# A change to a kernel

A Trainium2 kernel in raw Bass. Each change is traced through the code before it is run; then its result is given, and at the end why.

## The inputs

The reference program's inputs, by name, type and shape:

~~~text
L0_attn_u: float32 [2, 512, 256]
L0_attn_in_proj_kernel: float32 [256, 1288]
L0_attn_conv1d_weight: float32 [768, 4]
L0_attn_conv1d_bias: float32 [768]
L0_attn_dt_bias: float32 [8]
L0_attn_A_log: float32 [8]
L0_attn_D: float32 [8]
L0_attn_norm_weight: float32 [512]
L0_attn_out_proj_kernel: float32 [512, 256]
L0_ffn_in_gamma: float32 [256]
L0_ffn_in_beta: float32 [256]
L0_ffn_agg_w: float32 [256, 256]
L0_ffn_agg_b: float32 [256]
L0_ffn_pn_gamma: float32 [256]
L0_ffn_pn_beta: float32 [256]
L0_ffn_d1_w: float32 [256, 1024]
L0_ffn_d1_b: float32 [1024]
L0_ffn_d2_w: float32 [1024, 256]
L0_ffn_d2_b: float32 [256]
L0_ffn_bc_w: float32 [256, 256]
L0_ffn_bc_b: float32 [256]
L0_ffn_gate_w: float32 [256, 256]
L0_ffn_gate_b: float32 [256]
L0_ffn_out_gamma: float32 [256]
L0_ffn_out_beta: float32 [256]
~~~

## The kernel

This version passes the check below. Parts that the changes do not touch are left out, as marked.

~~~python
from contextlib import ExitStack
import concourse.bass as bass
from concourse import mybir
F32 = mybir.dt.float32
BF16 = mybir.dt.bfloat16
F32R = mybir.dt.float32r
AX = mybir.AxisListType
ALU = mybir.AluOpType
ACT = mybir.ActivationFunctionType
P = 128
def macaron_program(nc: bass.Bass, a, out):
    NB, L, D = a["u"].shape
    KT = D // P
    NT = NB * L // P
    NC = L // P
    DI, CW = a["out_proj"].shape[0], a["conv_w"].shape[1]
    NH = a["D"].shape[0]
    HD = DI // NH
    CD = a["conv_w"].shape[0]
    CT = CD // P
    XT = DI // P
    H = a["d1_w"].shape[1]
    HT = H // P
    STEPS = 4
    PAIRS = NT // 2
    LAST = [NC * (b + 1) - 1 for b in range(NB)]
    ORDER = [3, 0, 7, 1, 2, 4, 5, 6]
    EPS_LN, EPS_FFN = 1e-5, 1e-6
    with ExitStack() as ctx:
        def sb(name, shape, dt=F32):
            return ctx.enter_context(nc.sbuf_tensor(name, shape, dt))
        def sem(name):
            return ctx.enter_context(nc.semaphore(name))
        banks = [ctx.enter_context(nc.psum_tensor(f"bank{i}", [P, 512], F32)) for i in (0, 1)]
        seg_ps = ctx.enter_context(nc.psum_tensor("seg_ps", [P, 1024], F32))
        banks += [seg_ps[:, 0:512], seg_ps[:, 512:1024]]
        banks += [ctx.enter_context(nc.psum_tensor(f"bank{i}", [P, 512], F32)) for i in (4, 5, 6, 7)]
        bank = [x[:, :] for x in banks]
        x_sb = [sb(f"x{n}", [P, NT, D]) for n in range(3)]
        x_sb.append(x_sb[0])
        xn = sb("xn", [P, NT, D])
        NI = a["in_proj"].shape[1]
        with ExitStack() as in_proj_only:
# ... lines 44 to 56 stand in the diff
        tri = sb("tri", [P, P])
        below = sb("below", [P, P], BF16)
        quarter = sb("quarter", [P, 9])
        q_all, q_plus, q_high, q_hi = [quarter[:, n:n + 1] for n in range(5, 9)]
        head_of_row = sb("head_of_row", [P, NH])
        tile_of_row = sb("tile_of_row", [P, 4])
        row_tiles = sb("row_tiles", [P, 16])
        ones_r = sb("ones_r", [P, P], F32R)
        mhalf = sb("mhalf", [P, 1])
        w_out = sb("w_out", [P, XT, D])
        w_gate = sb("w_gate", [P, KT, D])
        w_agg = sb("w_agg", [P, KT, D])
        w_bc = sb("w_bc", [P, KT, D])
        w_d1 = sb("w_d1", [P, 3, KT, H], BF16)
        w_d2 = sb("w_d2", [P, 3, HT, D], BF16)
        conv_w = sb("conv_w", [P, CT, CW])
        gate_b_parts = sb("gate_b_parts", [P, D], F32R)
        gam = sb("gam", [P, D])
        bet = sb("bet", [P, D])
        head_par = sb("head_par", [P, 3, NH])
        ROWS = [[("in_gamma", KT), ("in_beta", KT), ("agg_b", KT), ("pn_gamma", KT), ("pn_beta", KT)],
                [("d2_b", KT), ("d1_b", HT), ("norm_w", XT), ("conv_b", CT)]]
        row_at, n_rows = {}, [0, 0]
        for g, group in enumerate(ROWS):
            for name, n in group:
                row_at[name] = (g, n_rows[g], n)
                n_rows[g] += n
        rows = [yd[0:n_rows[g], 0, g * P:(g + 1) * P] for g in range(2)]
        xl = yd[0:NB * KT, 0, 2 * P:3 * P]
        cols = [sb(f"cols{g}", [P, n_rows[g]]) for g in range(2)]
        def col(name):
            g, at, n = row_at[name]
            return cols[g][:, at:at + n]
        OTHERS = [i for i in range(NT) if i not in LAST]
        PAIR = [[2 * g, 2 * g + 1] for g in range(PAIRS)]
        LN = [("in", PAIR[g], EPS_LN) for g in range(PAIRS)]
        LN_ORDER = [("out", 0), ("out", 1), ("mamba", 0), ("mamba", 1), ("out", 2), ("out", 3), ("mamba", 2), ("mamba", 3),
            ("in2", 0), ("in2", 1), ("in2", 2), ("in2", 3), ("in2", 4), ("in2", 5), ("out2", 0), ("in2", 6),
            ("in2", 7), ("out2", 1), ("out2", 2), ("out2", 3)]
        OUT1, MAMBA, IN2, OUT2 = {}, {}, {}, {}
        for kind, g in LN_ORDER:
            {"out": OUT1, "mamba": MAMBA, "in2": IN2, "out2": OUT2}[kind][g] = len(LN)
            LN.append({"out": ("out", PAIR[g % PAIRS], EPS_FFN), "mamba": ("mamba", PAIR[g % PAIRS], EPS_LN), "in2": ("in", [ORDER[g]], EPS_LN),
                       "out2": ("out", ORDER[2 * (g % PAIRS):2 * (g % PAIRS) + 2], EPS_FFN)}[kind])
        LN_TILES = [g[1] for g in LN]
        LN_EPS = [g[2] for g in LN]
        bn_before = [sum(len(t) for t in LN_TILES[:k]) for k in range(len(LN_TILES) + 1)]
        bn = sb("bn", [P, bn_before[-1], 6])
        mv = sb("mv", [P, bn_before[-1], 2])
        ve = sb("ve", [P, bn_before[-1]])
        rstd = sb("rstd", [P, bn_before[-1]])
        nb = sb("nb", [P, NT])
        nb_in = sb("nb_in", [P, NT])
        last_ve = sb("last_ve", [P, NB])
        last_rstd = sb("last_rstd", [P, NB])
        xnn = sb("xnn", [P, NB, D])
        sz = sb("sz", [P, NT, DI])
        sg, o = sz[:, :, 0:D], sz[:, :, D:2 * D]
        xcol = sb("xcol", [P, KT, NB])
        xc_col = sb("xc_col", [P, KT, NB])
        xsq = sb("xsq", [P, KT, NB])
        xg = sb("xg", [P, KT, NB + 1])
        c0 = sb("c0", [P, KT])
        th = sb("th", [P, NB, KT, NB])
        T = sb("T", [P, KT, 7, NB])
        Hh = sb("Hh", [P, HT, 3, NB])
        d2b = sb("d2b", [P, KT, 3, NB])
        def high(t):
            return t.bitcast(BF16)[:, :, :, 1::2]
        T_high, H_high, d2b_high = high(T[:, :, :, :]), high(Hh[:, :, :, :]), high(d2b[:, :, :, :])
# ... lines 127 to 132 stand in the diff
        rs = sb("rs", [P, NB])
        gW = sb("gW", [P, HT])
        c1 = sb("c1", [P, HT])
        c1_half = sb("c1_half", [P, HT])
        gWm = sb("gWm", [P, HT, NB])
        hc = sb("hc", [P, HT, NB])
        hs = sb("hs", [P, HT, NB])
        hb = sb("hb", [P, HT, NB])
        warm = sb("warm", [P, 1])
        bc_b_parts = sb("bc_b_parts", [P, D], F32R)
        cv = sb("cv", [P, 3, L])
        flat_cv = cv[:, :, :].rearrange("p t n -> p (t n)")
        uT = flat_cv[:, 0:2 * DI].rearrange("p (s t n) -> p s t n", s=2, n=P)
        usq = flat_cv[:, 2 * DI:3 * DI]
        xc = sb("xc", [P, CT, NB * L])
        flat_xc = xc[:, :, :].rearrange("p t n -> p (t n)")
        raw = [flat_xc[:, q * KT * H // 2:(q + 1) * KT * H // 2] for q in range(4)]
        xnT1 = flat_xc[:, 2 * KT * H:2 * KT * H + KT * NT * P].rearrange("p (t n) -> p t n", t=KT)
        AT_IN, AT_MEAN, AT_VAR, AT_DOWN, HW = 0, 8, 24, 32, 8
        def part(q, c):
            w = (w_d1, w_d2)[q // 2][:, c, :, :].rearrange("p t n -> p (t n)")
            n = KT * H // 2
            return w[:, q % 2 * n:(q % 2 + 1) * n]
        N64 = NT * NH
        dtv = sb("dtv", [P, NT, NH])
        dtn = sb("dtn", [P, NT, NH])
        dte = sb("dte", [P, NT, NH])
        dtl = sb("dtl", [P, NT, NH])
        dt = sb("dt", [P, NT, NH])
        ea = sb("ea", [P, NH])
        dA = sb("dA", [P, NT, NH])
        cs = sb("cs", [P, NT, NH])
        tot = dte
        ecs = sb("ecs", [P, NT, NH])
        dec = sb("dec", [P, NT, NH])
        rest, erest = dtn, dtl
        wd = sb("wd", [P, NT, NH])
        QT = NT // 2
        cs_hi = sb("cs_hi", [P, 2, P], F32R)
        cs_rows = sb("cs_rows", [P, 2, P])
        seg_mov = sb("seg_mov", [P, 2, NH, P], F32R)
        E_Sd = sb("E_Sd", [P, 2 * NH * P + 2 * DI])
        E_first = E_Sd[:, 0:2 * NH * P].rearrange("p (j h l) -> p j h l", j=2, h=NH)
        Sd = E_Sd[:, 2 * NH * P:].rearrange("p (j n) -> p j n", j=2)
        raw_in = E_Sd[:, 0:KT * NI].rearrange("p (t n) -> p t n", t=KT)
        E_BUFFERS = 6
        def E(p):
            j = p % E_BUFFERS
            return E_first[:, j, :, :] if j < 2 else E_more[:, j - 2, :, :]
        after = sb("after", [P, P])
        Bt = sb("Bt", [P, 2, P])
        cs4 = Bt
        rows_gate_b = Bt[0:2, :, :].rearrange("o a p -> o (a p)")
        rows_bc_b = yd[0:2, 1, 0:D]
        bc_b_low = yd[0:2, 1, D:2 * D]
        xt = sb("xt", [P, NT, DI])
        w_rest = [xt[:, 2 * q:2 * q + 2, :].rearrange("p t n -> p (t n)") for q in range(4)]
        xw = sb("xw", [P, 2, DI])
        XDT_ORDER = [0, 1, 2, 4, 3, 5, 6, 7]
        S_first = x_sb[0][:, :, :].rearrange("p t n -> p (t n)").rearrange("p (s n) -> p s n", n=DI)
        ss = sb("ss", [P, NT])
        se = sb("se", [P, NT])
        sr = sb("sr", [P, NT])
        ld_xl, ld_agg, ld_gate, ld_bc, ld_aff, ld_head, ld_in, ld_conv, ld_out = map(
            sem, "ld_xl ld_agg ld_gate ld_bc ld_aff ld_head ld_in ld_conv ld_out".split())
        ld_rows = [sem(f"ld_rows{g}") for g in range(2)]
        ld_x = [sem(f"ld_x{b}") for b in range(NB)]
        ld_d = [sem(n) for n in ("ld_d1_first", "ld_d1_second", "ld_d2_first", "ld_d2_second")]
        consts_zeroed, consts_done, gamma_ready, beta_ready, out_scaled = map(
            sem, "consts_zeroed consts_done gamma_ready beta_ready out_scaled".split())
        rows_T, cols_ready = map(sem, "rows_T cols_ready".split())
        bn_done, ag_done, ve_done, rstd_done, nb_done, nb_in_done, xn_first, xn_mamba, xn2_done, xnn_done = map(
            sem, "bn_done ag_done ve_done rstd_done nb_done nb_in_done xn_first xn_mamba xn2_done xnn_done".split())
        last_ve_done, last_rstd_done = map(sem, "last_ve_done last_rstd_done".split())
        xnT_ps, xnT_done, gate_ps, sg_done = map(sem, "xnT_ps xnT_done gate_ps sg_done".split())
        w_in_hi, w_in_lo, xnT_hi, xnT_lo = map(sem, "w_in_hi w_in_lo xnT_hi xnT_lo".split())
        xnT2_ps, xnT2_done, gate2_ps, sg2_done = map(sem, "xnT2_ps xnT2_done gate2_ps sg2_done".split())
        w_hi, w_left, w_mid, w_lo = map(sem, "w_hi w_left w_mid w_lo".split())
        centre_done, d2b_done, warm_done = map(sem, "centre_done d2b_done warm_done".split())
        xl_ps, xl_done, beta_in_done, xg_done = map(sem, "xl_ps xl_done beta_in_done xg_done".split())
# ... lines 213 to 240 left out
        def every_partition(v):
            return as_row(v).to_broadcast([P, v.shape[0]])
        def all_of(n):
            return 16 * n
        STATES = [i for i in range(NT) if i % NC < NC - 1]
        Z_ORDER = [3, 0, 7, 1, 2, 4, 5, 6]
        def state(i):
            n = STATES.index(i)
            return S_first[:, n, :] if n < NT // 2 else S_more[:, n - NT // 2, :]
# ... lines 250 to 268 left out
        def _(sp):
# ... lines 270 to 278 left out
            for h in range(2):
                rows_of = a["d2_w"][h * H // 2:(h + 1) * H // 2, :]
                sp.dma_start(raw[2 + h].rearrange("p (t n) -> p t n", n=D), rows_of.rearrange("(t p) n -> p t n", p=P)).then_inc(ld_d[2 + h], 16)
            for b in range(NB):
                sp.dma_start(x_sb[0][:, NC * b:NC * (b + 1), :], x_tiles[:, NC * b:NC * (b + 1), :]).then_inc(ld_x[b], 16)
            sp.dma_start(rows_gate_b, as_row(a["gate_b"]).to_broadcast([2, D])).then_inc(ld_gate, 16)
            sp.dma_start(gam[:, :], every_partition(a["out_gamma"])).then_inc(ld_aff, 16)
            sp.dma_start(bet[:, :], every_partition(a["out_beta"])).then_inc(ld_aff, 16)
            for n, name in enumerate(("dt_bias", "A_log", "D")):
# ... lines 288 to 290 left out
            sp.dma_start(rows_bc_b, as_row(a["bc_b"]).to_broadcast([2, D])).then_inc(ld_bc, 16)
            sp.dma_start(w_bc[:, :, :], a["bc_w"].rearrange("(t p) n -> p t n", p=P)).then_inc(ld_bc, 16)
            sp.dma_start(raw_in, a["in_proj"].rearrange("(t p) n -> p t n", p=P)).then_inc(ld_in, 16)
            sp.dma_start(w_out[:, :, :], a["out_proj"].rearrange("(t p) n -> p t n", p=P)).then_inc(ld_out, 16)
            for p, i in enumerate(ORDER):
                sp.wait_ge(x_done, NT + p + 1)
                sp.dma_start(out_tiles[:, i, :], x_sb[3][:, i, :]).then_inc(stored, 16)
            sp.wait_ge(stored, all_of(NT))
        @block.gpsimd
        def _(pool):
            for t, v in ((ident, 0.0), (ones, 1.0), (avg, 1.0 / D), (tri, 1.0), (after, 1.0), (mhalf, -0.5)):
# ... lines 302 to 304 left out
            pool.memset(T[:, :, 3, :], 1.0).then_inc(rows_zeroed, 1)
# ... lines 306 to 312 left out
            def inv_root(dst, src, n):
                return pool.tensor_tensor(dst, src, mhalf[:, 0:1].to_broadcast([P, n]), ALU.pow)
# ... lines 315 to 321 left out
            def add_beta(x, part):
                pool.wait_ge(beta_ready, 1)
                pool.tensor_tensor(x[:, part, :], x[:, part, :],
                                   bet[:, :].unsqueeze(1).to_broadcast([P, part.stop - part.start, D]), ALU.add).then_inc(xb_done, 1)
# ... lines 326 to 341 left out
            def seg_moving(g):
                pool.wait_ge(row_of, 8)
                pool.wait_ge(cs_rows_done, 5)
                pool.tensor_tensor(seg_mov[:, g, :, :], cs_rows[:, g, :].unsqueeze(1).to_broadcast([P, NH, P]),
                                   head_of_row[:, :].unsqueeze(2).to_broadcast([P, NH, P]), ALU.mult).then_inc(mov_done, 1)
            def seg_stationary(g):
                pool.wait_ge(z_ps, NT)
                pool.wait_ge(proj_ps, NB * CT)
                pool.wait_ge(cs_rows_done, 5)
                pool.tensor_tensor(seg_stat[:, QT * g:QT * (g + 1), :], cs_hi[:, g, :].bitcast(F32).unsqueeze(1).to_broadcast([P, QT, P]),
                                   tile_of_row[:, :].unsqueeze(2).to_broadcast([P, QT, P]), ALU.mult).then_inc(stat_done, 1)
            def per_head(dst, src, w):
                return pool.tensor_tensor(dst.rearrange("p (h q) -> p h q", h=NH), src.rearrange("p (h q) -> p h q", h=NH),
                                          w.unsqueeze(2).to_broadcast([P, NH, HD]), ALU.mult)
            def x_scaled(i):
                pool.wait_ge(xt_done, i + 1)
                pool.tensor_tensor(by_channel_head(x_by_D(i)), xt[:, i, :].rearrange("p (t a q) -> p t a q", t=XT, q=HD),
                                   head_par[:, 2, :].rearrange("p (t a) -> p t a", t=XT).unsqueeze(3).to_broadcast([P, XT, NH // XT, HD]),
# ... lines 360 to 383 left out
            def add_xn2(p):
                i = ORDER[p]
                pool.wait_ge(ob_done, NT + p + 1)
# ... lines 387 to 461 left out
        def _(act):
# ... lines 463 to 473 left out
            def gate(i):
                act.wait_ge(gate_ps, i + 1)
                act.activation(sg[:, i, :], bank[(2, 3, 6, 7)[i % 4]][:, 0:D], ACT.Tanh, scale=0.5).then_inc(sg_done, 1)
# ... lines 477 to 581 left out
            def evac_xnT2(p):
# ... lines 583 to 586 left out
                act.activation(xnT2[:, p % 2, :, :], bank[1][:, 0:D].rearrange("p (t n) -> p t n", t=KT), ACT.Copy)\
                   .then_inc(xnT2_done, 1)
            def gate2(p):
                act.wait_ge(gate2_ps, p + 1)
                act.activation(sg[:, ORDER[p], :], bank[2 + p % 2][:, 0:D], ACT.Tanh, scale=0.5).then_inc(sg2_done, 1)
# ... lines 592 to 705 left out
        def _(pe):
# ... lines 707 to 735 left out
            def gate(i):
# ... lines 737 to 743 left out
                dst = bank[(2, 3, 6, 7)[i % 4]][:, 0:D]
# ... lines 745 to 761 left out
                last.then_inc(xl_ps, 1)
            def thought_in():
                pe.wait_ge(xnn_done, NB)
                pe.wait_ge(Bt_done, len(STATES))
                for b in range(NB):
                    for t in range(KT):
                        last = pe.matmul(bank[5][:, AT_IN + t * NB + b:AT_IN + t * NB + b + 1], xnn[:, b, t * P:(t + 1) * P], ident[:, P - 1:P],
                                         start=True, stop=True)
                last.then_inc(last_ps, 1)
            def thought_agg(f):
                if f == 0:
                    pe.wait_ge(ld_agg, 16)
                    pe.wait_ge(beta_in_done, 1)
                pe.wait_ge(xg_done, f + 1)
                if f == 1:
                    pe.wait_ge(conv_done, (CW - 1) * NB * CT)
                width = NB + 1 if f == 0 else NB
                for m in range(KT):
                    at = m * (NB + 1)
                    for t in range(KT):
                        last = pe.matmul(bank[4][:, at:at + width], w_agg[:, t, m * P:(m + 1) * P], xg[:, t, 0:width],
                                         start=(t == 0), stop=(t == KT - 1))
                last.then_inc(agg_ps, 1)
            def first_mean(f):
                pe.wait_ge(th0_done, NB + f)
                for t in range(KT):
                    last = average(AT_MEAN, t, th[:, f, t, :])
                last.then_inc(mean0_ps, 1)
            def bias_of_hidden(t):
                pe.wait_ge(ld_d[t], 16)
                pe.wait_ge(cols_ready, 1)
                for m in range(HT):
                    last = pe.matmul(bank[6][:, t * HT + m:t * HT + m + 1], raw[t][:, m * P:(m + 1) * P], col("pn_beta")[:, t:t + 1],
                                     start=True, stop=True)
                last.then_inc(c1_ps, 1)
            def means(f, s):
                n = STEPS * f + s
                pe.wait_ge(sq_lo, n + 1)
                if n == 0:
                    pe.wait_ge(centre_done, 4)
                    pe.wait_ge(rows_zeroed, 3)
                for t in range(KT):
                    last = pe.matmul(bank[5][:, AT_MEAN:AT_MEAN + 7 * NB], centre[:, 2, :], T_high[:, t, :, :], start=(t == 0), stop=(t == KT - 1))
                last.then_inc(mean_ps, 1)
            def up(f, s):
                n = STEPS * f + s
                if n == 0:
                    pe.wait_ge(w_lo, 2 * KT)
                    pe.wait_ge(d2b_done, 3)
                    pe.wait_ge(c0_done, 1)
                width = 4 if n == 0 else 3
                for m in range(HT):
                    for c in range(3):
                        for t in range(KT):
                            last = pe.matmul(bank[4][:, m * HW:m * HW + width * NB], w_d1[:, c, t, m * P:(m + 1) * P], T_high[:, t, 0:width, :],
                                             start=(c == 0 and t == 0), stop=(c == 2 and t == KT - 1))
                last.then_inc(h_ps, 1)
            def carried(f, s):
                pe.wait_ge(moments_done, STEPS * f + s + 1)
                both = bank[5][:, AT_DOWN:AT_DOWN + KT * 3 * NB]
                pe.matmul(both, ident_b[:, :], d2b_high[:, :, :, :], start=True, stop=False)
                for m in range(KT):
                    for t in range(KT):
                        pe.matmul(both[:, m * 3 * NB:(m + 1) * 3 * NB], centre[:, 0 if t == m else 1, :], T_high[:, t, 0:3, :], start=False, stop=False)
            def down(f, s):
                n = STEPS * f + s
                pe.wait_ge(h_lo, n + 1)
                if n == 0:
                    pe.wait_ge(w_lo, 8)
                for m in range(KT):
                    for c in range(3):
                        for t in range(HT):
                            last = pe.matmul(bank[5][:, AT_DOWN + m * 3 * NB:AT_DOWN + (m + 1) * 3 * NB], w_d2[:, c, t, m * P:(m + 1) * P],
                                             H_high[:, t, :, :], start=False, stop=(m == KT - 1 and c == 2 and t == HT - 1))
                last.then_inc(d2_ps, 1)
            def spread_bias(f):
                pe.wait_ge(ld_bc, all_of(2))
                pe.wait_ge(bc_b_done, 3)
                pe.matmul(bank[4], ones_r[:, :], bc_b_parts[:, :].unsqueeze(1).to_broadcast([P, NB, D]), start=True, stop=False)
            def spread(f):
# ... lines 842 to 848 stand in the diff
            bias_of_hidden(0)
            thought_agg(0)
            turn_rows(1)
            first_mean(0)
            for s in range(STEPS):
                means(0, s)
                up(0, s)
                carried(0, s)
                if s == 0:
                    bias_of_hidden(1)
                if s == 2:
                    turn(0, 0)
                if s == 3:
                    turn(0, 1)
                down(0, s)
            def idle_products(n):
                for _ in range(n):
                    pe.matmul(bank[5], ident_b[:, :], w_d1[:, 0, 0, 0:512], start=True, stop=True)
            def dt_products(tiles):
                base = DI + CD
                pe.wait_ge(w_in_lo, KT)
                for i in tiles:
                    pe.wait_ge(xnT_lo, i // 2 + 1)
                    tok = slice(i * P, (i + 1) * P)
                    dst = bank[5][:, i * 2 * NH:(i + 1) * 2 * NH]
                    for t in range(KT):
                        pe.matmul(dst, xnT[:, 0, t, tok], w_in[:, :, t, base:base + NH], start=(t == 0), stop=False)
                        last = pe.matmul(dst[:, 0:NH], xnT[:, 1, t, tok], w_in[:, 0, t, base:base + NH], start=False, stop=(t == KT - 1))
                    last.then_inc(dt_ps, 1)
            PARTS = ((0, 0), (0, 1), (1, 0))
            def project(n):
                b, ct = divmod(n, CT)
                if n < 2:
                    pe.wait_ge(sg_done, 5 + n)
                elif n == 2:
                    pe.wait_ge(ob_done, NT)
                else:
                    pe.wait_ge(conv_done, (CW - 1) * (n - 2))
                pe.wait_ge(w_in_lo, KT)
                pe.wait_ge(xnT_lo, (b + 1) * NC // 2)
                for t in range(KT):
                    for w, x in PARTS:
                        last = pe.matmul(bank[(2, 3, 4)[n % 3]], w_in[:, w, t, DI + ct * P:DI + (ct + 1) * P], xnT[:, x, t, b * L:(b + 1) * L],
                                         start=(t == 0 and w + x == 0), stop=(t == KT - 1 and w == 1))
                last.then_inc(proj_ps, 1)
            def gate_z(n):
                after_last_reader(6 + n % 2, "z", n)
                if n < 2:
                    pe.wait_ge(sg_done, 7 + n)
                pe.wait_ge(w_in_lo, KT)
                i = Z_ORDER[n]
                pe.wait_ge(xnT_lo, i // 2 + 1)
                for t in range(KT):
                    for x, w in PARTS:
                        last = pe.matmul(bank[6 + n % 2], xnT[:, x, t, i * P:(i + 1) * P], w_in[:, w, t, 0:DI],
                                         start=(t == 0 and w + x == 0), stop=(t == KT - 1 and x == 1))
                last.then_inc(z_ps, 1)
            def sums():
                pe.wait_ge(dA_done, 1)
                moving = dA[:, :, :].rearrange("p t h -> p (t h)")
                pe.matmul(bank[5][:, 0:N64], tri[:, :], moving, start=True, stop=True)
                pe.matmul(bank[5][:, N64:2 * N64], ones[:, :], moving, start=True, stop=True).then_inc(cs_ps, 1)
            def turn_x(i):
                pe.wait_ge(xc_done, CT * (i // NC) + XT)
                after_last_reader(i % 2, "x", i)
                for t in range(XT):
                    last = pe.transpose(bank[i % 2][:, t * P:(t + 1) * P], xc[:, t, i * P:(i + 1) * P], ident[:, :])
                last.then_inc(xt_ps, 1)
            def turn_B(n):
                i = STATES[n]
                pe.wait_ge(xc_done, CT * (i // NC) + XT + 1)
                if n > 0:
                    pe.wait_ge(Bt_done, n)
                else:
                    pe.wait_ge(cs_done, 2)
                    pe.wait_ge(rest_done, 1)
                pe.transpose(bank[5][:, 0:P], xc[:, XT, i * P:(i + 1) * P], ident[:, :]).then_inc(Bt_ps, 1)
            def new_state(n):
                pe.wait_ge(xw_done, n + 1)
                pe.wait_ge(Bt_done, n + 1)
                after_last_reader(6 + n % 2, "state", n)
                pe.matmul(bank[6 + n % 2], Bt[:, n % 2, :], xw[:, n % 2, :], start=True, stop=True).then_inc(st_ps, 1)
            def segments(p):
# ... lines 932 to 942 left out
                for j in range(2):
                    last = pe.matmul(bank[2 + j], ident_b[:, :], below[:, :].unsqueeze(1).to_broadcast([P, 4, P]), start=False, stop=True)
# ... lines 945 to 963 left out
            def within_chunk(p):
# ... lines 965 to 967 left out
                for h in range(NH):
# ... lines 969 to 977 left out
            def project_out(p):
# ... lines 979 to 981 left out
                for t in range(XT):
                    last = pe.matmul(bank[7][:, 0:D], uT[:, p % 2, t, :], w_out[:, t, :],
# ... lines 984 to 992 left out
            def gate2(p):
                pe.wait_ge(xnT2_done, p + 1)
                if p < 2:
                    pe.wait_ge(E_done, NT)
                else:
                    pe.wait_ge(sg2_done, p - 1)
                dst = bank[2 + p % 2][:, 0:D]
# ... lines 1000 to 1152 left out
        def _(dve):
# ... lines 1154 to 1167 left out
            wide = lambda v: v.unsqueeze(2).to_broadcast([P, v.shape[1], NB])
# ... lines 1169 to 1182 left out
            over_t = lambda v: v.unsqueeze(1).to_broadcast([P, KT, NB])
# ... lines 1184 to 1190 left out
            def last_columns():
# ... lines 1192 to 1200 left out
                dve.tensor_copy(xg[:, :, NB:NB + 1], col("in_beta").unsqueeze(2)).then_inc(beta_in_done, 1)
# ... lines 1202 to 1210 left out
                dve.wait_ge(agg_ps, 1)
                dve.tensor_tensor(c0[:, :], agg_out[:, :, NB], col("agg_b"), ALU.add).then_inc(c0_done, 1)
                dve.wait_ge(c0_done, 1)
                dve.wait_ge(rs_done, 1)
                for b in range(NB):
                    dve.scalar_tensor_tensor(out=th[:, 0, :, b], in0=agg_out[:, :, b], scalar=rs[:, b:b + 1], in1=c0[:, :], op0=ALU.mult,
                                             op1=ALU.add).then_inc(th0_done, 1)
            def hidden_bias():
                dve.wait_ge(c1_ps, 2)
                dve.tensor_tensor(c1_half[:, :], bank[6][:, 0:HT], col("d1_b"), ALU.add).then_inc(c1_done, 1)
                dve.wait_ge(c1_done, 1)
                dve.tensor_tensor(c1[:, :], bank[6][:, HT:2 * HT], c1_half[:, :], ALU.add).then_inc(c1_done, 1)
            def second_thought():
                dve.wait_ge(agg_ps, 2)
                dve.tensor_tensor(th[:, 1, :, :], agg_out[:, :, 0:NB], wide(c0[:, :]), ALU.add).then_inc(th0_done, 1)
            def thought_centred(f):
                dve.wait_ge(mean0_ps, f + 1)
                mean = bank[5][:, AT_MEAN:AT_MEAN + NB]
                dve.tensor_tensor(T[:, :, 0, :], th[:, f, :, :], over_t(mean), ALU.subtract).then_inc(th_done, 1)
                dve.tensor_copy(mu[:, 0, :], mean).then_inc(mu_done, 1)
            def thoughts(f, s):
                return (STEPS + 1) * f + s + 1
            def step_parts(f, s):
                n = STEPS * f + s
                now = T[:, :, 0, :]
                dve.wait_ge(th_done, thoughts(f, s))
                dve.tensor_tensor(T[:, :, 1, :], now, T_high[:, :, 0, :], ALU.subtract).then_inc(t_left, 1)
                dve.tensor_tensor(T[:, :, 4, :], now, now, ALU.mult).then_inc(sq_done, 1)
                dve.wait_ge(t_left, n + 1)
                dve.tensor_tensor(T[:, :, 2, :], T[:, :, 1, :], T_high[:, :, 1, :], ALU.subtract).then_inc(t_lo, 1)
                dve.wait_ge(sq_done, n + 1)
                dve.tensor_tensor(T[:, :, 5, :], T[:, :, 4, :], T_high[:, :, 4, :], ALU.subtract).then_inc(sq_left, 1)
                dve.wait_ge(sq_left, n + 1)
                dve.tensor_tensor(T[:, :, 6, :], T[:, :, 5, :], T_high[:, :, 5, :], ALU.subtract).then_inc(sq_lo, 1)
            def step_mean(f, s):
                n = STEPS * f + s
                sums = bank[5][:, AT_MEAN:AT_MEAN + 2 * HW].rearrange("p (k r) -> p k r", k=2)[:, :, 0:3 * NB]
                dve.wait_ge(mean_ps, n + 1)
                dve.tensor_reduce(moments[:, :, :], sums.rearrange("p k (c b) -> p k b c", c=3), AX.X, ALU.add).then_inc(moments_done, 1)
                dve.wait_ge(moments_done, n + 1)
                dve.tensor_tensor(m2[:, :], moments[:, 0, :], moments[:, 0, :], ALU.mult).then_inc(m2_done, 1)
                dve.wait_ge(mu_done, thoughts(f, s))
                dve.tensor_tensor(mu[:, (s + 1) % 2, :], moments[:, 0, :], mu[:, s % 2, :], ALU.add).then_inc(mu_done, 1)
                dve.wait_ge(m2_done, n + 1)
                dve.scalar_tensor_tensor(out=vs[:, :], in0=moments[:, 1, :], scalar=EPS_FFN, in1=m2[:, :], op0=ALU.add,
                                         op1=ALU.subtract).then_inc(vs_done, 1)
            def step_shift(n):
                dve.wait_ge(moments_done, n + 1)
                dve.wait_ge(gW_done, 1)
                dve.tensor_tensor(gWm[:, :, :], gW[:, :].unsqueeze(2).to_broadcast([P, HT, NB]),
                                  moments[:, 0, :].unsqueeze(1).to_broadcast([P, HT, NB]), ALU.mult).then_inc(gWm_done, 1)
            def step_sum(n):
                dve.wait_ge(h_ps, n + 1)
                hidden = bank[4][:, 0:HT * HW].rearrange("p (m r) -> p m r", m=HT)[:, :, 0:3 * NB]
                dve.tensor_reduce(hs[:, :, :], hidden.rearrange("p m (c j) -> p m j c", c=3), AX.X, ALU.add).then_inc(hs_done, 1)
                if n == 0:
                    dve.tensor_copy(gW[:, :], bank[4][:, 0:HT * HW].rearrange("p (m r) -> p m r", m=HT)[:, :, 3 * NB]).then_inc(gW_done, 1)
                    step_shift(0)
            def step_hidden(n):
                dve.wait_ge(hs_done, n + 1)
                dve.wait_ge(gWm_done, n + 1)
                dve.tensor_tensor(hc[:, :, :], hs[:, :, :], gWm[:, :, :], ALU.subtract).then_inc(hc_done, 1)
                dve.wait_ge(hc_done, n + 1)
                dve.wait_ge(rs_done, n + 2)
                dve.wait_ge(c1_done, 2)
                for b in range(NB):
                    dve.scalar_tensor_tensor(out=hb[:, :, b], in0=hc[:, :, b], scalar=rs[:, b:b + 1], in1=c1[:, :], op0=ALU.mult,
                                             op1=ALU.add).then_inc(hb_done, 1)
            def step_gelu(n):
                dve.wait_ge(gelu_done, n + 1)
                dve.tensor_tensor(Hh[:, :, 1, :], Hh[:, :, 0, :], H_high[:, :, 0, :], ALU.subtract).then_inc(h_left, 1)
                dve.wait_ge(h_left, n + 1)
                dve.tensor_tensor(Hh[:, :, 2, :], Hh[:, :, 1, :], H_high[:, :, 1, :], ALU.subtract).then_inc(h_lo, 1)
            def step_end(f, s):
                n = STEPS * f + s
                dve.wait_ge(d2_ps, n + 1)
                dve.tensor_reduce(T[:, :, 0, :], bank[5][:, AT_DOWN:AT_DOWN + KT * 3 * NB].rearrange("p (t c b) -> p t b c", t=KT, c=3),
                                  AX.X, ALU.add).then_inc(th_done, 1)
            def repeat_thought(f):
                dve.wait_ge(th_done, thoughts(f, STEPS))
# ... lines 1291 to 1297 stand in the diff
                dve.scalar_tensor_tensor(out=o[:, i, :], in0=sg[:, i, :], scalar=1.0, in1=bank[4][:, b * D:(b + 1) * D],
                                         op0=ALU.add, op1=ALU.mult).then_inc(ob_done, 1)
            def out_centred(k):
                dve.wait_ge(gamma_ready, 1)
                for n, i in enumerate(LN_TILES[k]):
                    dve.scalar_tensor_tensor(out=o[:, i, :], in0=o[:, i, :], scalar=mv[:, bn_before[k] + n, 0:1], in1=gam[:, :],
                                             op0=ALU.subtract, op1=ALU.mult).then_inc(og_done, 1)
            def out_added(before, k):
                dve.wait_ge(rstd_done, k + 1)
                for n, i in enumerate(LN_TILES[k]):
                    dve.wait_ge(og_done, before + n + 1)
                    dve.wait_ge(xb_first, i + 1)
                    at = bn_before[k] + n
                    dve.scalar_tensor_tensor(out=x_sb[1][:, i, :], in0=o[:, i, :], scalar=rstd[:, at:at + 1],
                                             in1=x_sb[0][:, i, :], op0=ALU.mult, op1=ALU.add).then_inc(x_done, 1)
            def centred_2(p):
                i, at = ORDER[p], bn_before[OUT2[p // 2]] + p % 2
                dve.scalar_tensor_tensor(out=o[:, i, :], in0=o[:, i, :], scalar=mv[:, at, 0:1], in1=gam[:, :],
                                         op0=ALU.subtract, op1=ALU.mult).then_inc(og_done, 1)
            def added_2(p):
                i, at = ORDER[p], bn_before[OUT2[p // 2]] + p % 2
                dve.wait_ge(rstd_done, OUT2[p // 2] + 1)
                dve.wait_ge(og_done, NT + p + 1)
                dve.wait_ge(xb_done, p + 1)
                dve.scalar_tensor_tensor(out=x_sb[3][:, i, :], in0=o[:, i, :], scalar=rstd[:, at:at + 1],
                                         in1=x_sb[2][:, i, :], op0=ALU.mult, op1=ALU.add).then_inc(x_done, 1)
            tiles_of = lambda t: lambda n, i: t[:, i, :]
            x = x_sb[0]
            def first_bn(i):
                dve.wait_ge(ld_x[i // NC], 16)
                dve.bn_stats(bn[:, i, :], x[:, i, :]).then_inc(bn_done, 1)
            def first_ve(g):
                for i in PAIR[g]:
                    dve.wait_ge(bn_done, i + 1)
                    dve.bn_aggr(mv[:, i, :], bn[:, i, :]).then_inc(ag_done, 1)
                dve.wait_ge(ag_done, 2 * g + 2)
                dve.tensor_scalar(ve[:, 2 * g:2 * g + 2], mv[:, 2 * g:2 * g + 2, 1], EPS_LN, None, ALU.add).then_inc(ve_done, 1)
            def first_bias(g):
                dve.wait_ge(rstd_done, g + 1)
                dve.scalar_tensor_tensor(out=nb_in[:, 2 * g:2 * g + 2], in0=mv[:, 2 * g:2 * g + 2, 0], scalar=-1.0, in1=rstd[:, 2 * g:2 * g + 2],
                                         op0=ALU.mult, op1=ALU.mult).then_inc(nb_in_done, 1)
            def low_in(t):
                dve.wait_ge(w_in_hi, t + 1)
                dve.tensor_tensor(w_in[:, 1, t, :], raw_in[:, t, :], w_in[:, 0, t, :].bitcast(F32), ALU.subtract).then_inc(w_in_lo, 1)
            def tile_beta(i):
                dve.wait_ge(beta_ready, 1)
                dve.wait_ge(xn_first, i + 1)
                dve.tensor_tensor(x[:, i, :], x[:, i, :], bet[:, :], ALU.add).then_inc(xb_first, 1)
            def gate_bias():
                dve.wait_ge(ld_gate, all_of(2))
                dve.wait_ge(consts_done, 3)
                dve.wait_ge(rows_zeroed, 1)
                dve.tensor_scalar(gate_b_parts[0:2, :], rows_gate_b, -1.0, None, ALU.mult).then_inc(gate_b_done, 1)
                dve.wait_ge(gate_b_done, 1)
                dve.scalar_tensor_tensor(out=gate_b_parts[0:2, :], in0=gate_b_parts[0:2, :].bitcast(F32), scalar=after[0:2, 0:1],
                                         in1=rows_gate_b, op0=ALU.mult, op1=ALU.add).then_inc(gate_b_done, 1)
            def broadcast_bias():
                dve.wait_ge(ld_bc, all_of(2))
                dve.wait_ge(rows_zeroed, 2)
                dve.tensor_scalar(bc_b_low, rows_bc_b, 0.5, None, ALU.mult).then_inc(bc_b_done, 1)
                dve.tensor_scalar(bc_b_parts[0:2, :], rows_bc_b, -0.5, None, ALU.mult).then_inc(bc_b_done, 1)
                dve.wait_ge(bc_b_done, 2)
                dve.scalar_tensor_tensor(out=bc_b_parts[0:2, :], in0=bc_b_parts[0:2, :].bitcast(F32), scalar=after[0:2, 0:1],
                                         in1=bc_b_low, op0=ALU.mult, op1=ALU.add).then_inc(bc_b_done, 1)
            def row_constants():
                dve.tensor_reduce(head_of_row[:, :], ident[:, :].rearrange("p (j h) -> p h j", h=NH), AX.X, ALU.add).then_inc(row_of, 1)
                dve.tensor_reduce(row_tiles[:, :], ident[:, :].rearrange("p (j h) -> p j h", h=NH), AX.X, ALU.add).then_inc(row_of, 1)
                dve.tensor_scalar(below[:, :], tri[:, :], -1.0, 1e30, ALU.add, ALU.mult).then_inc(row_of, 1)
                dve.tensor_reduce(quarter[:, 0:4], ident[:, :].rearrange("p (q n) -> p q n", q=4), AX.X, ALU.add).then_inc(row_of, 1)
            def row_signs():
                dve.wait_ge(row_of, 4)
                dve.tensor_reduce(tile_of_row[:, :], row_tiles[:, :].rearrange("p (r t) -> p t r", t=QT), AX.X, ALU.add).then_inc(row_of, 1)
                dve.tensor_reduce(quarter[:, 6:8], quarter[:, 0:4].rearrange("p (q n) -> p q n", q=2), AX.X, ALU.add).then_inc(row_of, 1)
                dve.tensor_tensor(quarter[:, 4:6], quarter[:, 0:2], quarter[:, 2:4], ALU.subtract).then_inc(row_of, 1)
                dve.wait_ge(row_of, 7)
                dve.tensor_tensor(q_hi, quarter[:, 4:5], q_all, ALU.subtract).then_inc(row_of, 1)
            centring()
            last_columns()
            without_high(0, 0, 1024)
            without_high(1, 0, 1024)
# ... lines 1378 to 1453 left out
            by_tile = lambda v: v.unsqueeze(1).to_broadcast([P, NT, NH])
            flat = lambda v: v[:, :, :].rearrange("p t h -> p (t h)")
            def dt_start():
                dve.wait_ge(ld_head, all_of(3))
                dve.wait_ge(dt_ps, NT)
                sums = bank[5][:, 0:2 * N64].rearrange("p (t c h) -> p t c h", t=NT, c=2)
# ... lines 1460 to 1471 left out
            heads = lambda v: v.rearrange("p (h q) -> p h q", h=NH)
# ... lines 1473 to 1481 left out
            def sums():
                dve.wait_ge(cs_ps, 1)
                dve.tensor_copy(flat(cs), bank[5][:, 0:N64]).then_inc(cs_done, 1)
                dve.tensor_copy(cs4[:, :, :].rearrange("p g (r n) -> p g r n", r=4),
                                bank[5][:, 0:N64].rearrange("p (g n) -> p g n", g=2).unsqueeze(2).to_broadcast([P, 2, 4, N64 // 2])).then_inc(cs_done, 1)
# ... lines 1487 to 1510 left out
            def weighted_x(n):
# ... lines 1512 to 1516 left out
                dve.tensor_tensor(heads(xw[:, n % 2, :]), heads(bank[i % 2]), wd[:, i, :].unsqueeze(2).to_broadcast([P, NH, HD]), ALU.mult)\
                   .then_inc(xw_done, 1)
            def decayed_state(n):
# ... lines 1520 to 1522 left out
                dve.tensor_tensor(heads(Sd[:, n % 2, :]), heads(state(i - 1)), dec[:, i, :].unsqueeze(2).to_broadcast([P, NH, HD]),
# ... lines 1524 to 1532 left out
            def weights(p):
                dve.wait_ge(E_done, p + 1)
                dve.wait_ge(G_ps, p + 1)
                dve.tensor_tensor(E(p), E(p), bank[1][:, 0:P].unsqueeze(1).to_broadcast([P, NH, P]), ALU.mult)\
                   .then_inc(M_done, 1)
            def residual(p):
# ... lines 1539 to 1541 left out
                dve.scalar_tensor_tensor(out=x_sb[2][:, i, :], in0=bank[7][:, 0:D], scalar=sr[:, i:i + 1],
# ... lines 1543 to 1566 left out
            def state_part(p):
# ... lines 1568 to 1572 left out
                dve.tensor_tensor(heads(yo[:, offs(p) % 2, :]), heads(bank[7]), ecs[:, i, :].unsqueeze(2).to_broadcast([P, NH, HD]), ALU.mult)\
# ... lines 1574 to 1806 left out
_SHORT = {
    "u": "L0_attn_u", "in_proj": "L0_attn_in_proj_kernel", "conv_w": "L0_attn_conv1d_weight", "conv_b": "L0_attn_conv1d_bias",
    "dt_bias": "L0_attn_dt_bias", "A_log": "L0_attn_A_log", "D": "L0_attn_D", "norm_w": "L0_attn_norm_weight",
# ... lines 1810 to 1830 left out
~~~

## The check

Each version is built for the chip and then run in the instruction-level simulator with its race detector on. The run must end, and the outputs must be finite and agree with the reference within bounds. A version can fail by a data race, a semaphore race, a deadlock, NaN or inf, wrong values, a read of memory that it has not written, or a refusal by the build. The simulator fills memory that was never written with NaN and refuses most reads of bytes that still belong to an earlier tile.

## Change 1, to the kernel above

~~~diff
--- before.py
+++ after.py
@@ -44,13 +44,12 @@
             xnT = in_proj_only.enter_context(nc.sbuf_tensor("xnT", [P, 2, KT, NT * P], F32R))
             w_in = in_proj_only.enter_context(nc.sbuf_tensor("w_in", [P, 2, KT, NI], F32R))
         xnT2 = sb("xnT2", [P, 2, KT, P])
-        th_rep = sb("th_rep", [P, KT, NB, P])
         yo = sb("yo", [P, 2, DI])
         S_more = sb("S_more", [P, 2, DI])
         yd = sb("yd", [P, 2, DI])
         seg_stat = sb("seg_stat", [P, NT, P], F32R)
         E_more = sb("E_more", [P, 4, NH, P])
-        beyond_w_in = sb("beyond_w_in", [P, 2 * KT * NI - NT * P - 4 * NH * P])
+        beyond_w_in = sb("beyond_w_in", [P, 2 * KT * NI - NT * P - 4 * NH * P + KT * NB * P])
         ident = sb("ident", [P, P])
         ones = sb("ones", [P, P])
         avg = sb("avg", [P, P])
@@ -127,6 +126,7 @@
         ident_b = sb("ident_b", [P, P], BF16)
         centre = sb("centre", [P, 3, P], BF16)
         mu = sb("mu", [P, 2, NB])
+        th_half = sb("th_half", [P, NB, KT])
         m2 = sb("m2", [P, NB])
         moments = sb("moments", [P, 2, NB])
         vs = sb("vs", [P, NB])
@@ -842,7 +842,7 @@
                 pe.wait_ge(rep_done, NB * (f + 1))
                 for b in range(NB):
                     for t in range(KT):
-                        last = pe.matmul(bank[4][:, b * D:(b + 1) * D], th_rep[:, t, b, :], w_bc[:, t, :], start=False,
+                        last = pe.matmul(bank[4][:, b * D:(b + 1) * D], th_half[:, b, t:t + 1].to_broadcast([P, P]), w_bc[:, t, :], start=False,
                                          stop=(b == NB - 1 and t == KT - 1))
                 last.then_inc(bc_ps, 1)
             last_in()
@@ -1291,7 +1291,7 @@
                 dve.wait_ge(mu_done, thoughts(f, STEPS))
                 mean = mu[:, STEPS % 2, :]
                 for b in range(NB):
-                    dve.tensor_scalar(th_rep[:, :, b, :], T[:, :, 0, b].unsqueeze(2).to_broadcast([P, KT, P]), mean[:, b:b + 1], 0.5,
+                    dve.tensor_scalar(th_half[:, b, :], T[:, :, 0, b], mean[:, b:b + 1], 0.5,
                                       ALU.add, ALU.mult).then_inc(rep_done, 1)
             def gated(i):
                 b = i // NC
~~~

### Trace

1. Hunks in order.
 - Layout: `th_rep` (KT·NB·P elements) is removed from the region that reuses `xnT` and `w_in`. `yo`, `S_more`, `yd`, `seg_stat` and `E_more` move down, and `beyond_w_in` grows by the same amount.
 - `th_half` [P, NB, KT] fp32 is added beside `mu`.
 - `spread`: the stationary operand becomes `th_half[:, b, t:t+1]` broadcast to [P, P]; bank 4 and `bc_ps` are unchanged.
 - `repeat_thought`: `tensor_scalar` writes `th_half[:, b, :]`; `rep_done` is kept.

2. Sizes. `bank[4][:, b * D:(b + 1) * D]` with NB=2 fits D=256, so KT=2. With DI=512, NH=8, CD=768 and NT=8, NI=1288. `xnT` is 2·2·1024=4096 elements and `w_in` is 5152, together 9248.
 - Old: xnT2 0–512, th_rep 512–1024, yo 1024–2048, S_more 2048–3072, yd 3072–4096, seg_stat 4096–5120, E_more 5120–9216, beyond 32.
 - New: xnT2 0–512, yo 512–1536, S_more 1536–2560, yd 2560–3584, seg_stat 3584–4608, E_more 4608–8704, beyond 544, end 9248.

 The end is the same, so `ident` and later tensors do not slide under `w_in`. `th_half` costs 16 bytes per partition; no space sum is needed.

3. Early use of `yd`: does a second-layer `xnT` write reach it too soon? `xnT` planes are high t0 0–1024, high t1 to 2048, low t0 to 3072, low t1 to 4096. Formerly `rows_bc_b` lay on low t1 tokens 512–767 and `bc_b_low` on tokens 768–1023. Now they lie on low t1 tokens 0–255 and 256–511, which are pairs 0 and 1, written earliest. This is a real change in who overwrites the bytes. The writer lines are left out, but the data flow decides. `xnT` feeds `project`, so it comes from the mamba norm of `x_sb[1]`. `out_added` forms `x_sb[1]` from `o`, and `gated` forms `o` from bank 4 after `spread(0)`. That accumulation is opened by `spread_bias`, which has `pe.wait_ge(bc_b_done, 3)`; the third increment is on the last instruction reading `bc_b_low`, behind those that read `rows_bc_b`. Even pair 0 follows both reads.

4. `rows` and `xl` now lie at 2560–2944, low t0 tokens 512–895. Their readers are PE turns made before the first thought: `turn_rows(1)` precedes `first_mean(0)`, and `xl_ps` feeds the first thought's columns. The Trainium skill (TensorE) states that matmuls complete in program order, so `bc_ps` covers them as well. `yd` ends at 3584, below `w_in` at 4096, so early weight splitting cannot touch it.

5. Late use. `seg_stat` now covers low t1 tokens 512–1023 and the first 512 elements of `w_in`. Its writer has `pool.wait_ge(z_ps, NT)` and `pool.wait_ge(proj_ps, NB * CT)`, with values 8 and 12. Those cover every projection and gate read; the dt products feed `cs_rows_done` through cs. `E_more` stays inside `w_in`; E comes from segments, which need `seg_stat`, so it is later still.

6. `S_more`, `yo` and `yd` late: does a new range have a later reader than the old one? Old `S_more` covered low t0 for all tokens. New `S_more` covers high t1 tokens 512–1023 and low t0 tokens 0–511. `project(11)` and `gate_z(7)` (tile 6) read both planes before a single `then_inc` on their last matmul, so a wait that covered the old plane covers the new one. The same holds for `yo` and `yd`, whose ranges again take in both token halves. Some of those writers are left out; no PE reader group is new to any of them.

7. `th_half` write. `T[:, :, 0, b]` is [P, 2] and the output is [P, 2]; `mean[:, b:b + 1]` is a pointer scalar and 0.5 an immediate, which VectorE accepts. b=0 and b=1 write elements 0–1 and 2–3, all four. `rep_done` reaches 2 for f=0 and 4 for f=1, matching `NB * (f + 1)`.

8. `th_half` read. For b=1, t=1 the operand is element 3 of each partition with step 0 and count 128, so dim 0 remains the partition. Every stationary column holds the value that `th_rep[:, 1, 1, :]` held. It is fp32 against fp32 `w_bc`, so types agree. The Trainium skill's fast-weight-load path excludes fp32, and its stated step range includes 0. The product shape [128, 256] in bank 4 is unchanged.

9. Does the f=1 write overtake `spread(0)`'s reads? `repeat_thought(1)` waits on `th_done` at thoughts(1,4)=10, whose producer waits `d2_ps` at 8, from `down(1,3)`. That PE product is issued after `spread(0)`, and PE completes in order. This closes the reuse.

10. The riskiest access is the second-layer low `xnT` write for pair 0 over `rows_bc_b`; `pe.wait_ge(bc_b_done, 3)` closes it through `spread(0)` and `x_sb[1]`. A smaller doubt is builder acceptance of a step-0 stationary operand. No fault is established, so the forecast is a pass.

Verdict before the run: it passes the check (chance of passing: 85 in 100).

### Result

The version passed the check.

## Why change 1 passed

A near version failed with a data race:

~~~text
RaceCondition: Single-core race (core 0)
READ(ident) without proper synchronization with prior op WRITE(w_in) which is DVE instruction #146, but this READ is only synchronized with DVE instructions through #132.
Prior Instruction I-2710 : DVE TensorTensor wait:S[w_in_hi]>=2 out=[dt.float32r@w_in_set+3864:[[5152, 128], [1, 1288]]] in=[dt.float32@E_Sd_set+1288:[[3072, 128], [1, 1288]], dt.float32@w_in_set+1288:[[5152, 128], [1, 1288]]] op=AluOpType.subtract  update:S[w_in_lo]++1
[cut]
~~~

From that version to this one:

~~~diff
--- before.py
+++ after.py
@@ -45,5 +45,4 @@
             w_in = in_proj_only.enter_context(nc.sbuf_tensor("w_in", [P, 2, KT, NI], F32R))
         xnT2 = sb("xnT2", [P, 2, KT, P])
-        th_half = sb("th_half", [P, NB, KT])
         yo = sb("yo", [P, 2, DI])
         S_more = sb("S_more", [P, 2, DI])
@@ -51,5 +50,5 @@
         seg_stat = sb("seg_stat", [P, NT, P], F32R)
         E_more = sb("E_more", [P, 4, NH, P])
-        beyond_w_in = sb("beyond_w_in", [P, 2 * KT * NI - NT * P - 4 * NH * P])
+        beyond_w_in = sb("beyond_w_in", [P, 2 * KT * NI - NT * P - 4 * NH * P + KT * NB * P])
         ident = sb("ident", [P, P])
         ones = sb("ones", [P, P])
@@ -128,4 +127,5 @@
         centre = sb("centre", [P, 3, P], BF16)
         mu = sb("mu", [P, 2, NB])
+        th_half = sb("th_half", [P, NB, KT])
         m2 = sb("m2", [P, NB])
         moments = sb("moments", [P, 2, NB])
~~~

The weak point is where `ident` starts. `xnT` and `w_in` are allocated in an inner scope, and the tensors after them reuse that space, so they must fill 4096 + 5152 = 9248 elements before `ident`. Removing `th_rep` takes out 512. `2 * KT * NI - NT * P - 4 * NH * P + KT * NB * P` is 32 + 512 = 544, and 512 + 3·1024 + 1024 + 4096 + 544 = 9248, so `ident` begins exactly where `w_in` ends.

The near version put the four-element `th_half` in this region and left `beyond_w_in` at 32. The sum was 8740, which put `ident` at about 8740–8868, under `w_in`. The message names that pair. I-2710 writes `w_in` from offset 3864 for 1288 elements, region elements 7960–9248, which cover all of `ident`. The reader of `ident` was synchronized with DVE only through #132, and the write is #146. No wait orders them, because the program treats `ident` as a constant apart from `w_in`. By the same sum `ones` and `avg` also lay inside, and `tri` for all but a few elements; the message does not name them.

The deciding rule comes from the code's layout: constants that stay live beside `w_in` must lie past its end. The message confirms it.

The trace in hindsight. The forecast was right, and step 2 decided it with "The end is the same", recounted as 9248. Steps 3 and 6 rest partly on left-out writers of `xnT`, `yo` and `yd`, and step 5 on the left-out body of `segments`. Step 9 takes the place of `spread(0)` in PE order from left-out calls; printed lines support it, since `thought_agg(1)` waits for `conv_done`, which follows projections that need the first `spread`. The pass settles, for the build and simulator, the doubt in step 10 over the step-0 stationary operand, and finds no race in the shifted overlays. The chip was not run.

To carry over. When a tensor is removed from, or shrunk in, a region that reuses another tensor's space, add up the region again and check that its padding still puts every constant live at the same time past the end of the older tensor.
